# A change to a kernel

A Trainium2 kernel in raw Bass. Each change is traced through the code before it is run; then its result is given, and at the end why.

## The inputs

From the reference program:

~~~python
kernel_name = 'mk_adaln_d1_jaxref_r4_f38356'
_drawn_inputs = setup_inputs
def setup_inputs(seed: int=0):
    np.random.seed(seed)
    _w = jnp.asarray
    def _L0_attn_setup():
        import jax, jax.numpy as jnp
        import numpy as np
        HEADS = 16
        DIM_HEAD = 64
        SCALE = DIM_HEAD ** (-0.5)
        key = jax.random.key(seed)
        k1, k2, k3 = jax.random.split(key, 3)
        B, N, D = (4, 1024, 256)
        inner = HEADS * DIM_HEAD
        x = jax.random.normal(k1, (B, N, D), dtype=jnp.float32)
        w_qkv = jax.random.normal(k2, (D, 3 * inner), dtype=jnp.float32) * D ** (-0.5)
        w_out = jax.random.normal(k3, (inner, D), dtype=jnp.float32) * inner ** (-0.5)
        b_out = jnp.zeros((D,), dtype=jnp.float32)
        return {'x': x, 'w_qkv': w_qkv, 'w_out': w_out, 'b_out': b_out}
    _L0_attn_in = _L0_attn_setup()
    def _L0_ffn_setup():
        import jax, jax.numpy as jnp
        import numpy as np
        B, S, F, E, K = (4, 256, 256, 8, 2)
        H = 4 * F
        key = jax.random.key(seed)
        ks = jax.random.split(key, 7)
        def xavier(k, shape):
            fan_in, fan_out = (shape[-2], shape[-1])
            scale = jnp.sqrt(6.0 / (fan_in + fan_out))
            return jax.random.uniform(k, shape, jnp.float32, -scale, scale)
        return {'x': jax.random.normal(ks[0], (B, S, F), jnp.float32), 'Wg': xavier(ks[1], (F, E)), 'bg': jnp.zeros((E,), jnp.float32), 'W1': xavier(ks[2], (E, F, H)), 'b1': jnp.zeros((E, H), jnp.float32), 'W2': xavier(ks[3], (E, H, F)), 'b2': jnp.zeros((E, F), jnp.float32)}
    _L0_ffn_in = _L0_ffn_setup()
    _L0_c = _w((lambda *s: np.random.randn(*s).astype(np.float32) * 0.05)(1, 256))
    _L0_wmod = _w((lambda *s: np.random.randn(*s).astype(np.float32) * 0.05)(256, 6 * 256) * 256 ** (-0.5))
    _d = {'L0_attn_x': _L0_attn_in['x'], 'L0_attn_w_qkv': _L0_attn_in['w_qkv'], 'L0_attn_w_out': _L0_attn_in['w_out'], 'L0_attn_b_out': _L0_attn_in['b_out'], 'L0_ffn_Wg': _L0_ffn_in['Wg'], 'L0_ffn_bg': _L0_ffn_in['bg'], 'L0_ffn_W1': _L0_ffn_in['W1'], 'L0_ffn_b1': _L0_ffn_in['b1'], 'L0_ffn_W2': _L0_ffn_in['W2'], 'L0_ffn_b2': _L0_ffn_in['b2'], 'L0_c': _L0_c, 'L0_wmod': _L0_wmod}
    _x0 = _d['L0_attn_x']
    _d['L0_attn_x'] = jax.random.normal(jax.random.fold_in(jax.random.key(seed), 1), (1, 4096, 256), dtype=_x0.dtype)
    del _x0
    return _d
def setup_inputs(seed=0):
    import zlib
    import numpy as np
    out = dict(_drawn_inputs(seed))
    spreads = {'L0_attn_b_out': (0.0, 0.32),
     'L0_ffn_bg': (0.0, 0.504),
     'L0_ffn_b1': (0.0, 0.512),
     'L0_ffn_b2': (0.0, 0.417)}
    factors = {}
    for name, (base, spread) in spreads.items():
        noise = np.random.default_rng([zlib.crc32(name.encode()), seed]).standard_normal(out[name].shape)
        drawn = base * np.exp(spread * noise) if base else spread * noise
        out[name] = jnp.asarray(drawn.astype(out[name].dtype))
    for name, factor in factors.items():
        out[name] = (out[name] * factor).astype(out[name].dtype)
    return out
~~~

## The kernel

This version passes the check below. Parts that the changes do not touch are left out, as marked.

~~~python
from contextlib import ExitStack
import concourse.bass as bass
from concourse import mybir
F32 = mybir.dt.float32
F32R = mybir.dt.float32r
BF16 = mybir.dt.bfloat16
F16 = mybir.dt.float16
I32 = mybir.dt.int32
ALU = mybir.AluOpType
ACT = mybir.ActivationFunctionType
AX = mybir.AxisListType.X
P = 128
N = 4096
D = 256
C = D // P
HD = 1024
J = HD // P
DH = 64
TILES = N // P
HALF = N // 2
WHOLE = 12582912.0
ST = 4
SBN = TILES // ST
STOK = ST * P
E = 8
FH = 1024
M = FH // P
GT = 16
GROUPS = TILES // GT
PAIRS = TILES // 2
CH = 4
CHUNKS = TILES // CH
GCH = GT // CH
HB = 3
KR = 4
BT = 384
BI = BT // P
COLS = N // P
META = E + 2
ROW = D + META
MAXB = 128
UNITS = 5
EPS = 1e-5
SCALE = DH ** -0.5
BIG = 3.0e38
def bc(ap, axis, shape):
    return ap.unsqueeze(axis).to_broadcast(shape)
class Link:
    def __init__(self, eng, sem):
        self.eng, self.sem, self.base, self.n = eng, sem, 0, 0
    def link(self, ins):
        self.n += 1
        ins.then_inc(self.sem, 1)
        self.eng.wait_ge(self.sem, self.base + self.n)
    def link_apart(self, ins, turn):
        self.link(ins)
        self.eng.sem_inc(turn, 1)
    def enter(self, reg):
        self.reg = reg
        self.eng.reg_mov(reg, self.base + self.n)
        self.begin()
    def begin(self):
        self.n = 0
        self.base = self.eng.snap(self.reg, min_val=0, max_val=60000)
    def end(self):
        self.eng.reg_add(self.reg, self.reg, self.n)
        self.n = 0
def adaln_block(nc, x, w_qkv, w_out, b_out, Wg, bg, W1, b1, W2, b2, cvec, wmod, out):
    ctx = ExitStack()
    with ctx:
        def sb(name, shape, dt, stack=ctx, side=None):
            return stack.enter_context(nc.sbuf_tensor(name, shape, dt, side=side))
        def sem(name):
            return ctx.enter_context(nc.semaphore(name))
        ps = ctx.enter_context(nc.psum_tensor("ps", [P, 8, 512], F32))
# ... lines 76 to 111 left out
        h_all = sb("h_all", [P, C, N], F32, ab_stack, "right")
        a_stack = ExitStack()
        ctx_acc = sb("ctx_acc", [P, J, DH], F32, a_stack)
        wvT = sb("wvT", [P, J, D], F32, a_stack)
        gate_raw, gate_s, gate_m = (wvT[:, 2 * i:2 * i + 2, :] for i in range(3))
        wout_sb = sb("wout_sb", [P, J, D], F32, a_stack)
        wqk_hi = sb("wqk_hi", [P, C, 2 * HD], F32R, a_stack)
        wqk_lo = sb("wqk_lo", [P, C, 2 * HD], F32R, a_stack)
        xn = sb("xn", [P, ST, D], F32, a_stack)
        ctx_n = xn.rearrange("p t (a e) -> p (t a) e", e=P)
        ln_s = sb("ln_s", [P, TILES, 6], F32, a_stack)
        ln_a = sb("ln_a", [P, TILES, 2], F32, a_stack)
        ln_v = sb("ln_v", [P, TILES], F32, a_stack)
        ln_i = sb("ln_i", [P, TILES], I32, a_stack)
        ln_t = sb("ln_t", [P, TILES], F32, a_stack)
        ln_r = sb("ln_r", [P, TILES], F32, a_stack)
        ln_b = sb("ln_b", [P, TILES], F32, a_stack)
        h_gap = sb("h_gap", [P, 32], F32, a_stack)
        h_q = sb("h_q", [P, HB, 2, C, STOK], F32R, a_stack)
        k_exp = sb("k_exp", [P, 2, STOK], F32, a_stack)
        k_tok = sb("k_tok", [P, KR, ST, P], F32, a_stack)
        q_exp = sb("q_exp", [P, 2, HD], F32, a_stack)
        cw = q_exp.rearrange("p a (j d) -> p (a j) d", d=D)
        q_max = sb("q_max", [P, 2, 2 * J], F32, a_stack)
        q_sum = sb("q_sum", [P, 2, 2 * J], F32, a_stack)
        q_rec = sb("q_rec", [P, 2, 2 * J], F32, a_stack)
        k_blk = sb("k_blk", [P, J], F32, a_stack)
        k_new = sb("k_new", [P, 2, J], F32, a_stack)
        k_alpha = sb("k_alpha", [P, 2, J], F32, a_stack)
        setup_stack = ExitStack()
        wqk_raw = sb("wqk_raw", [P, C, 2 * HD], F32, setup_stack)
        wmod_sb = sb("wmod_sb", [P, C, 6 * D], F32, setup_stack)
        setup_stack.close()
        q_n = sb("q_n", [P, 2, ST, HD], F32, a_stack)
        wv_raw = q_n[:, SBN % 2, 0:C, :]
        a_stack.close()
        b_stack = ExitStack()
        w1_hi = [sb("w1_hi0", [P, C, FH], F32R, b_stack)]
        w1_lo = [sb("w1_lo0", [P, C, FH], F32R, b_stack)]
        w2_hi = [sb("w2_hi0", [P, M, D], F32R, b_stack)]
        w2_lo = [sb("w2_lo0", [P, M, D], F32R, b_stack)]
        w1_raw = sb("w1_raw", [P, C, FH], F32, b_stack)
        w2_raw = sb("w2_raw", [P, M, D], F32, b_stack)
        listed = sb("listed", [P, BI, ROW], F32, b_stack)
        pad = sb("pad", [P, BI, ROW], F32, b_stack)
        bb_stack = ExitStack()
# ... lines 158 to 205 left out
        xrows = nc.dram_tensor("xrows", [N + BT, ROW], F32).ap()
# ... lines 207 to 234 left out
        s_xt = sem("s_xt")
        s_hhi = sem("s_hhi")
        s_hlo = sem("s_hlo")
        s_hlo0 = sem("s_hlo0")
        s_modg = sem("s_modg")
        s_kt = sem("s_kt")
        s_nm = sem("s_nm")
        s_ke = sem("s_ke")
        s_al = sem("s_al")
        s_kT = sem("s_kT")
        s_ctx = sem("s_ctx")
# ... lines 246 to 301 left out
        s_f2 = sem("s_f2")
        s_y = sem("s_y")
        s_added = sem("s_added")
        s_done = sem("s_done")
        s_turn = sem("s_turn")
        s_turn_dve = sem("s_turn_dve")
        s_turn_pe = sem("s_turn_pe")
        s_turn_act = sem("s_turn_act")
        s_turn_pool = sem("s_turn_pool")
        s_dve = sem("s_dve")
        s_pool = sem("s_pool")
        FOUR = 4
        ONE = 1
        THREE = 3
        DMA3 = 48
        CONSTS = 8
        IOTAS = 5
        KT, TR, CX = 4, 6, 7
        LN_OF = (0, 1, 1, 2, 2, 3, 3, 3)
        KN = SBN * J
        LAST = KN - J
        EARLY, DONE = J - 4, J - 2
        AT, IX, RT, LG = 0, 3, 4, 6
        AHEAD = 3
        RK0 = GT * E
        MA, MB, MG, MW = 4, 5, 4, 6
        XTB, Y0, Y2 = 4, 6, 3
        XT0 = (4, 6, 0)
        x_t = x.rearrange("a (t p) d -> p (a t) d", p=P)
        out_t = out[0:N, :].rearrange("(t p) d -> p t d", p=P)
        def xt_bank(s, c):
            return (TR, CX)[c] if s == 1 else 2 + c if s == 0 else c
        def three_terms(pairs):
            ops = [(a, b) for (ah, al), (bh, bl) in pairs for a, b in ((ah, bh), (ah, bl), (al, bh))]
            return [(a, b, i == 0, i == len(ops) - 1) for i, (a, b) in enumerate(ops)]
        def products(n):
            if n >= LAST + 2:
                return (n - 2,)
            if n == LAST + 1:
                return (n - 3, n - 2)
            return (n - 4, n - 3) if n >= 4 and n % 2 == 0 else ()
        def paired(m):
            return m < LAST
        def after(eng, sem_, count):
            if count > 0:
                eng.wait_ge(sem_, count)
        def block_numbers(eng, name):
            regs = [eng.alloc_register(f"plan{i}_{name}") for i in range(2 * E)]
            eng.reg_load(regs, plan[0:1, :])
            return regs
        def experts(eng, regs, body):
            for e in range(E):
                three = eng.snap(regs[e], min_val=1, max_val=2)
                two = eng.snap(regs[E + e], min_val=1, max_val=N // P // 2)
                body(e, e % 2, three, two, e == E - 1)
        def block_counter(eng, name):
            reg = eng.alloc_register(name)
            eng.reg_mov(reg, 0)
            return reg
        def now(eng, reg):
            return eng.snap(reg, min_val=0, max_val=MAXB)
        block = ctx.enter_context(nc.Block())
        @block.sync
        def _(sp):
            def wait_reg(s, value):
                sp.wait_ge(s, value)
                sp.sem_inc(s_turn, 1)
# ... lines 369 to 391 left out
            sp.wait_ge(s_qn, TILES)
            sp.wait_ge(s_al, KN)
            def load_weights(e):
                sp.dma_start(w1_raw[:, :, :], W1[e, :, :].rearrange("(c p) n -> p c n", p=P)).then_inc(s_w1raw, 16)
                sp.dma_start(w2_raw[:, :, :], W2[e, :, :].rearrange("(m p) n -> p m n", p=P)).then_inc(s_w2raw, 16)
            def store_x1(c):
                sp.wait_ge(s_x1, (c + 1) * CH)
                sp.dma_start(out_t[:, c * CH:(c + 1) * CH, :], x_all[:, c * CH:(c + 1) * CH, :]).then_inc(s_xo[c], 16)
            xrows_t = xrows[0:N, :].rearrange("(t p) d -> p t d", p=P)
            def store_rows(c):
                sp.wait_ge(s_x1, (c + 1) * CH)
                sp.dma_start(xrows_t[:, c * CH:(c + 1) * CH, 0:D], x_all[:, c * CH:(c + 1) * CH, :]).then_inc(s_xr, 16)
            def store_weights(g):
                sp.wait_ge(s_wts, g + 1)
                sp.dma_start(xrows_t[:, g * GT:(g + 1) * GT, D:ROW], meta[:, g * GT:(g + 1) * GT, :]).then_inc(s_xr, 16)
# ... lines 407 to 428 left out
        def _(pool):
            pool.memset(ident[:, :], 0.0).then_inc(s_pool, 1)
            pool.memset(before_bf[:, :], 1.0).then_inc(s_pool, 1)
            pool.wait_ge(s_pool, 2)
            pool.affine_select(out=ident[:, :], in_=ident[:, :], compare_op=ALU.not_equal, fill=1.0,
                               base=0, pattern=[[-1, P]], channel_multiplier=1).then_inc(s_const, 1)
            pool.affine_select(out=before_bf[:, :], in_=before_bf[:, :], compare_op=ALU.is_gt, fill=0.0,
                               base=0, pattern=[[1, P]], channel_multiplier=-1).then_inc(s_const, 1)
            pool.memset(ones_bf[:, :], 1.0).then_inc(s_const, 1)
            pool.memset(mean_w[:, :], 1.0 / D).then_inc(s_const, 1)
            pool.iota(lane[:, :], pattern=[[-1, E]], base=E, channel_multiplier=0,
                      allow_small_or_imprecise_dtypes=True).then_inc(s_const, 1)
            pool.iota(list_start[:, :], pattern=[[N, E]], base=0, channel_multiplier=0,
                      allow_small_or_imprecise_dtypes=True).then_inc(s_const, 1)
            pool.iota(list_next[:, :], pattern=[[N, E]], base=0, channel_multiplier=0,
                      allow_small_or_imprecise_dtypes=True).then_inc(s_const, 1)
            pool.memset(ctx_acc[:, :, :], 0.0).then_inc(s_const, 1)
            def w_low_k(c):
                pool.wait_ge(s_whqk, 2 * C + c + 1)
                pool.tensor_tensor(wqk_lo[:, c, HD:2 * HD], wqk_raw[:, c, HD:2 * HD], wqk_hi[:, c, HD:2 * HD].bitcast(F32), ALU.subtract).then_inc(s_wlk, 1)
            for c in range(C):
                w_low_k(c)
            def h_lo(s, c):
                pool.wait_ge(s_hhi, s * C + (c + 1))
                pool.tensor_tensor(h_q[:, s % HB, 1, c, :], h_all[:, c, s * STOK:(s + 1) * STOK], h_q[:, s % HB, 0, c, :].bitcast(F32), ALU.subtract).then_inc(s_hlo, 1)
            def q_norm(s, i):
                pool.wait_ge(s_qr, s * ST + (i + 1))
                after(pool, s_ctx, (s - 1) * J)
                split = s == SBN - 1 and i == ST - 1
                for half in range(2) if split else (None,):
                    hs = slice(half * J, (half + 1) * J) if split else slice(0, 2 * J)
                    ins = pool.tensor_tensor(q_n[:, s % 2, i, :].rearrange("p (h d) -> p h d", d=DH)[:, hs, :],
                                             q_exp[:, i % 2, :].rearrange("p (h d) -> p h d", d=DH)[:, hs, :],
                                             bc(q_rec[:, i % 2, hs], 2, [P, hs.stop - hs.start, DH]), ALU.mult)
                    ins.then_inc(s_qh if half == 0 else s_qn, 1)
            for s in range(-1, SBN - 1):
                q_norm(s + 1, 0)
                if s + 2 < SBN:
                    for c in range(C):
# ... lines 468 to 471 left out
            pool.wait_ge(s_acc, KN)
            pool.wait_ge(s_al, KN)
            pool.wait_ge(s_fold, 1)
            pool.iota(token_of[:, :], pattern=[[P, TILES]], base=-HALF, channel_multiplier=1,
                      allow_small_or_imprecise_dtypes=True).then_inc(s_iota, 1)
            pool.iota(iota_lo[:, :], pattern=[[1, P]], base=0, channel_multiplier=0,
                      allow_small_or_imprecise_dtypes=True).then_inc(s_iota, 1)
            pool.iota(iota_hi[:, :], pattern=[[1, E * COLS]], base=0, channel_multiplier=0,
                      allow_small_or_imprecise_dtypes=True).then_inc(s_iota, 1)
            pool.iota(place_of[:, :, :], pattern=[[0, E], [P, COLS]], base=0, channel_multiplier=1,
                      allow_small_or_imprecise_dtypes=True).then_inc(s_iota, 1)
            pool.iota(pad_row[:, :].rearrange("p (a b) -> p a b", b=BI), pattern=[[0, E * COLS // BI + 1], [P, BI]], base=HALF,
                      channel_multiplier=1, allow_small_or_imprecise_dtypes=True).then_inc(s_iota, 1)
            pool.wait_ge(s_whi, 2)
            pool.tensor_tensor(w1_lo[0][:, :, :], w1_raw[:, :, :], w1_hi[0][:, :, :].bitcast(F32), ALU.subtract)
# ... lines 487 to 507 left out
            def gather(col, n, units=BI):
                pool.wait_ge(s_meta, n + ONE)
                pool.wait_ge(s_bt, n + BI - 1)
                pool.sem_inc(s_turn_pool, 1)
                pool.tensor_copy(gid[:, :], ids[:, bass.ds(col, BI)]).then_inc(s_gid, 1)
                pool.wait_ge(s_gid, n - 1)
                pool.sem_inc(s_turn_pool, 1)
                for i in range(units):
                    pool.indirect_dma_start(listed[:, i, :], None, xrows[:, :],
                                            bass.IndirectOffsetOnAxis(ap=gid[:, i:i + 1], axis=0)).then_inc(s_rows, 16)
            def rows_of(col, gv, size):
                pool.wait_ge(s_added, now(pool, u) * 16 + DMA3)
                pool.sem_inc(s_turn_pool, 1)
                pool.tensor_copy(y_id[:, 0:size], ids[:, bass.ds(col, size)]).then_inc(s_yid, 1)
                pool.wait_ge(s_yid, gv + 1)
            def scatter(gv, size):
                for i in range(size):
                    pool.wait_ge(s_y, gv * 3 + (i + 1 + THREE))
                    pool.sem_inc(s_turn_pool, 1)
                    pool.indirect_dma_start(out[:, :], bass.IndirectOffsetOnAxis(ap=y_id[:, i:i + 1], axis=0),
                                            y[:, i if size == 3 else BI + i, :], None, compute_op=ALU.add).then_inc(s_added, 16)
                pool.reg_add(u, u, size)
# ... lines 530 to 535 left out
                def ahead(j):
                    over = j // nb
                    col = e * COLS + 2 * j + three
                    if last:
                        pool.reg_mov(at, col * (1 - over))
                    else:
                        pool.reg_mov(at, col + over * (COLS - 2 * nb - three) + j // (nb + 1))
                    return pool.snap(at, min_val=0, max_val=E * COLS - 1)
# ... lines 544 to 563 left out
        def _(act):
            act.sem_inc(s_gelu, FOUR)
            def h_hi(s, c):
# ... lines 567 to 570 left out
                bank = xt_bank(s, c)
                hi = act.activation(h_q[:, s % HB, 0, c, :], ps[:, bank, :], ACT.Identity, bias=modc[:, 0, c:c + 1],
                                    scale=modc[:, 1, c:c + 1])
                if s == 0:
                    hi.then_inc(s_hhi, 1)
                    return
                act.activation(h_all[:, c, s * STOK:(s + 1) * STOK], ps[:, bank, :], ACT.Identity, bias=modc[:, 0, c:c + 1],
                               scale=modc[:, 1, c:c + 1]).then_inc(s_hhi, 1)
            def norm_x(s, tiles=range(ST)):
                if 0 in tiles:
                    act.wait_ge(s_ln, LN_OF[s] + 1)
                    after(act, s_xt, s * C)
                for t in tiles:
                    n = s * ST + t
                    last = act.activation(xn[:, t, :], x_all[:, n, :], ACT.Identity, bias=ln_b[:, n:n + 1], scale=ln_r[:, n:n + 1])
                if ST - 1 in tiles:
                    last.then_inc(s_xn, 1)
            def q_e(s, i):
                act.wait_ge(s_qs, s * ST + (i + 1))
                act.activation(q_exp[:, i % 2, :], q_exp[:, i % 2, :], ACT.Exp, scale=SCALE).then_inc(s_qe, 1)
            def k_ev(n):
                act.wait_ge(s_kT, n + 1)
                after(act, s_ctx, n - KR + 1)
                act.activation(k_tok[:, n % KR, :, :].rearrange("p t e -> p (t e)"), ps[:, TR, :], ACT.Copy).then_inc(s_kev, 1)
            def k_e(n):
                s, j = divmod(n, J)
                act.wait_ge(s_nm, n + 1)
                after(act, s_kT, n - 1)
                act.activation(k_exp[:, n % 2, :], ps[:, KT + n % 2, :], ACT.Exp, bias=k_new[:, s % 2, j:j + 1]).then_inc(s_ke, 1)
                after(act, s_acc, n - 2 * J + 1)
                act.activation(k_alpha[:, s % 2, j:j + 1], k_new[:, 1 - s % 2, j:j + 1], ACT.Exp, scale=-1.0,
                               bias=k_new[:, s % 2, j:j + 1]).then_inc(s_al, 1)
            act.wait_ge(s_cTc, 1)
            act.activation(silu_t[:, :], silu_c[:, :], ACT.Exp, scale=-1.0).then_inc(s_silu_e, 1)
            def w_high(half, c):
                col = slice(half * 512, (half + 1) * 512)
                act.activation(wqk_hi[:, c, col], wqk_raw[:, c, col], ACT.Copy).then_inc(s_whqk, 1)
            act.wait_ge(s_wq[0], 16)
            w_high(0, 0)
            w_high(0, 1)
            norm_x(0)
            act.wait_ge(s_wq[1], 16)
            w_high(1, 0)
            w_high(1, 1)
            act.wait_ge(s_modr, 1)
            for c in range(C):
                h_hi(0, c)
            act.wait_ge(s_wk, 16)
            for c in range(C):
                act.activation(wqk_hi[:, c, HD:2 * HD], wqk_raw[:, c, HD:2 * HD], ACT.Copy).then_inc(s_whqk, 1)
# ... lines 621 to 628 left out
            def wv_half(half):
                act.wait_ge(s_wvT, half + 1)
                act.activation(wvT[:, 4 * half:4 * half + 4, :].rearrange("p j f -> p (j f)"),
                               ps[:, 2 * half:2 * half + 2, :].rearrange("p b f -> p (b f)"), ACT.Copy).then_inc(s_wvTc, 1)
# ... lines 633 to 664 left out
            def w_part(par, n):
                if n < 2:
                    act.activation(w1_hi[par][:, n, :], w1_raw[:, n, :], ACT.Copy).then_inc(s_whi, 1)
                else:
                    m = slice((n - 2) * 4, (n - 2) * 4 + 4)
                    act.activation(w2_hi[par][:, m, :], w2_raw[:, m, :], ACT.Copy).then_inc(s_whi, 1)
            def copy_T(q):
                act.wait_ge(s_rT, q + 1)
                after(act, s_lg, q - 1)
                act.activation(x1T[:, q % 2, :], ps[:, RT + q % 2, :], ACT.Copy).then_inc(s_rTc, 1)
            def soft(g):
                act.wait_ge(s_lgs, g + 1)
                act.activation(probs[:, :, :], logit[:, :, :], ACT.Exp).then_inc(s_pe, 1)
            def lo_hot(c, ks=range(2)):
                g, cc = divmod(c, GCH)
                act.wait_ge(s_lohi, g + 1)
                after(act, s_idx, c - GCH + 1)
                for k in ks:
                    for i in range(CH):
                        act.activation(at_lo[:, cc, k, i, :], iota_lo[:, :], ACT.Abs, scale=-1.0, bias=spot_lo[:, g, k, cc * CH + i:cc * CH + i + 1]).then_inc(s_abs, 1)
                act.wait_ge(s_abs, (c * 2 + len(ks)) * CH)
                one = at_lo[:, cc, 0:len(ks), :, :].rearrange("p k i c -> p (k i c)")
                act.activation(one, one, ACT.Relu, scale=-1.0, bias=1.0).then_inc(s_loA, 1)
            act.wait_ge(s_const, CONSTS)
            act.wait_ge(s_iota, IOTAS)
# ... lines 690 to 713 left out
            def block_full(n, units):
                act.wait_ge(s_bt, n + BI)
                for c in range(C):
                    act.activation(xT_full[:, c, 0:units * P], ps[:, XTB + c, 0:units * P], ACT.Identity,
                                   bias=modc[:, 2, c:c + 1], scale=modc[:, 3, c:c + 1]).then_inc(s_bfull, 1)
            for i in range(BI):
                act.wait_ge(s_bt, i + 1)
                for c in range(C):
                    act.activation(xT_full[:, c, i * P:(i + 1) * P], ps[:, XT0[i] + c, 0:P], ACT.Identity,
                                   bias=modc[:, 2, c:c + 1], scale=modc[:, 3, c:c + 1]).then_inc(s_bfull, 1)
            w = block_counter(act, "w_act")
            def expert(e, par, three, two, last):
                def rows_block(size, parts):
                    T = size * P
# ... lines 728 to 734 left out
                    for k in range(M // 2):
                        act.wait_ge(s_f1, gv * 4 + (k + 1))
                        for m in (2 * k, 2 * k + 1):
                            src = ps[:, k, (m % 2) * T:(m % 2 + 1) * T] if size == 2 else ps[:, m % 4, 0:T]
                            ins = act.activation(hid[:, m, 0:T], src, ACT.Gelu_apprx_tanh, bias=b1_col[:, e, m:m + 1])
                        ins.then_inc(s_gelu, 1)
                        act.wait_ge(s_gelu, gv * 4 + (k + 1 + FOUR))
# ... lines 742 to 756 left out
        def _(dve):
# ... lines 758 to 762 left out
            def first_root(r, v, i):
                link(dve.tensor_scalar(i, v.bitcast(I32), 1, None, ALU.logical_shift_right))
                link(dve.tensor_scalar(r.bitcast(I32), i, -1.0, float(0x5f3759df), ALU.mult, ALU.add))
            def better_root(r, v, t):
                link(dve.tensor_tensor(t, r, r, ALU.mult))
                link(dve.scalar_tensor_tensor(t, t, -0.5, v, ALU.mult, ALU.mult))
                link(dve.scalar_tensor_tensor(r, t, 1.5, r, ALU.add, ALU.mult))
            def inverse_root(r, v, i, t):
                first_root(r, v, i)
                for _ in range(3):
                    better_root(r, v, t)
            def ln_stats(tiles):
                for t in tiles:
                    if t % ST == 0:
                        dve.wait_ge(s_x[t // ST], 16)
                    last = dve.bn_stats(ln_s[:, t, :], x_all[:, t, :])
                return last
            def ln_var(sbs):
                r = slice(sbs[0] * ST, (sbs[-1] + 1) * ST)
                for t in range(r.start, r.stop):
                    last = dve.bn_aggr(ln_a[:, t, :], ln_s[:, t, :])
                link(last)
                link(dve.tensor_scalar(ln_v[:, r], ln_a[:, r, 1], EPS, None, ALU.add))
                first_root(ln_r[:, r], ln_v[:, r], ln_i[:, r])
            def ln_root(sbs):
                r = slice(sbs[0] * ST, (sbs[-1] + 1) * ST)
                better_root(ln_r[:, r], ln_v[:, r], ln_t[:, r])
            def ln_shift(sbs):
                r = slice(sbs[0] * ST, (sbs[-1] + 1) * ST)
                dve.scalar_tensor_tensor(ln_b[:, r], ln_a[:, r, 0], -1.0, ln_r[:, r], ALU.mult, ALU.mult).then_inc(s_ln, 1)
            def ln_finish(sbs):
                ln_var(sbs)
                for _ in range(3):
                    ln_root(sbs)
                ln_shift(sbs)
            def q_a(s, i):
                n = s * ST + i
                dve.wait_ge(s_q, n + 1)
                after(dve, s_qn, n - 1)
                b = (i % 2) * 2
                q = ps[:, b:b + 2, :].rearrange("p b (h d) -> p (b h) d", d=DH)
                link(dve.tensor_reduce(q_max[:, i % 2, :], q, AX, ALU.max))
                dve.tensor_tensor(q_exp[:, i % 2, :].rearrange("p (h d) -> p h d", d=DH), q,
                                  bc(q_max[:, i % 2, :], 2, [P, 2 * J, DH]), ALU.subtract).then_inc(s_qs, 1)
            def q_b(s, i):
                dve.wait_ge(s_qe, s * ST + (i + 1))
                link(dve.tensor_reduce(q_sum[:, i % 2, :], q_exp[:, i % 2, :].rearrange("p (h d) -> p h d", d=DH), AX, ALU.add))
                dve.reciprocal(q_rec[:, i % 2, :], q_sum[:, i % 2, :]).then_inc(s_qr, 1)
            def w_low(n):
                dve.wait_ge(s_whqk, n + 1)
                col = slice((n // C) * 512, (n // C + 1) * 512)
                dve.tensor_tensor(wqk_lo[:, n % C, col], wqk_raw[:, n % C, col], wqk_hi[:, n % C, col].bitcast(F32), ALU.subtract).then_inc(s_wlqk, 1)
            def h_0(c):
                dve.wait_ge(s_hhi, c + 1)
                link(dve.tensor_scalar(h_all[:, c, 0:STOK], ps[:, xt_bank(0, c), :], modc[:, 1, c:c + 1], modc[:, 0, c:c + 1], ALU.mult, ALU.add))
                dve.tensor_tensor(h_q[:, 0, 1, c, :], h_all[:, c, 0:STOK], h_q[:, 0, 0, c, :].bitcast(F32), ALU.subtract).then_inc(s_hlo0, 1)
            dve.wait_ge(s_cT, 1)
            dve.tensor_copy(b1_col[:, :, :].rearrange("p e m -> p (e m)"), ps[:, 0, 64:128])
            dve.tensor_copy(silu_c[:, :], ps[:, 0, 0:C]).then_inc(s_cTc, 1)
            dve.wait_ge(s_silu_e, 1)
            link(dve.tensor_scalar(silu_t[:, :], silu_t[:, :], 1.0, None, ALU.add))
            link(dve.reciprocal(silu_t[:, :], silu_t[:, :]))
            link(dve.tensor_tensor(silu_c[:, :], silu_c[:, :], silu_t[:, :], ALU.mult))
            dve.tensor_copy(silu_b[:, :, :], bc(silu_c[:, :], 2, [P, C, P])).then_inc(s_silu, 1)
            link(ln_stats(range(ST)))
            ln_finish((0,))
            link(dve.memset(k_new[:, 1, :], BIG))
            w_low(0)
            w_low(1)
            dve.wait_ge(s_mod, 1)
            link(dve.tensor_copy(modc[:, 0:2, :].rearrange("p k c -> p (k c)"), ps[:, MA, 0:2 * C]))
            dve.tensor_scalar(modc[:, 1, :], modc[:, 1, :], 1.0, None, ALU.add).then_inc(s_modr, 1)
            w_low(2)
            w_low(3)
            dve.wait_ge(s_modr, 1)
            h_0(0)
            h_0(1)
            link(ln_stats(range(ST, 3 * ST)))
            q_a(0, 0)
            ln_finish((1, 2))
            q_a(0, 1)
            q_b(0, 0)
            dve.wait_ge(s_mod, 2)
            dve.tensor_copy(modc[:, 2:4, :].rearrange("p k c -> p (k c)"), ps[:, MB, 0:2 * C]).then_inc(s_modc, 1)
            q_a(0, 2)
            q_b(0, 1)
            dve.wait_ge(s_const, CONSTS)
            def gate_mod():
                dve.wait_ge(s_modc, 1)
                link(dve.tensor_scalar(modc[:, 3, :], modc[:, 3, :], 1.0, None, ALU.add))
                dve.tensor_copy(shift_b[:, :, :], bc(modc[:, 2, :], 2, [P, C, P]))
                dve.wait_ge(s_small, 48)
                dve.tensor_tensor(wg_mod[:, :, :], wg_raw[:, :, :], bc(modc[:, 3, :], 2, [P, C, E]), ALU.mult).then_inc(s_wgm, 1)
            def gate_size():
                dve.wait_ge(s_modg, 1)
                dve.tensor_scalar(gate_s[:, :, :], gate_raw[:, :, :], 0.0, 2.0, ALU.is_ge, ALU.mult)
                link(dve.tensor_scalar(gate_m[:, :, :], gate_raw[:, :, :], -1.0, None, ALU.mult))
                link(dve.tensor_tensor(gate_m[:, :, :], gate_m[:, :, :], gate_raw[:, :, :], ALU.max))
            def gate_sign():
                link(dve.tensor_scalar(gate_m[:, :, :], gate_m[:, :, :], 0.25, None, ALU.max))
                link(dve.scalar_tensor_tensor(gates[:, :, :], gate_s[:, :, :], 1.0, gate_m[:, :, :], ALU.subtract, ALU.mult))
                dve.wait_ge(s_small, 48)
                dve.tensor_tensor(bo_bc[:, :], bo_bc[:, :], gates[:, 0, :], ALU.mult).then_inc(s_gate, 1)
# ... lines 866 to 879 left out
                if n == 15:
                    ln_var((5, 6, 7))
                if n == 17:
                    ln_root((5, 6, 7))
                    ln_root((5, 6, 7))
                if n == 19:
                    ln_root((5, 6, 7))
                    ln_shift((5, 6, 7))
                if n == 21:
                    gate_size()
                if n == 23:
                    gate_sign()
                if n == 59:
                    gate_mod()
            def k_m(n):
                s, j = divmod(n, J)
                dve.wait_ge(s_kt, n + 1)
                after(dve, s_al, n - J + 1)
                link(dve.tensor_reduce(k_blk[:, j:j + 1], ps[:, KT + n % 2, :], AX, ALU.max, negate=True))
                dve.tensor_tensor(k_new[:, s % 2, j:j + 1], k_new[:, 1 - s % 2, j:j + 1], k_blk[:, j:j + 1], ALU.min).then_inc(s_nm, 1)
            def acc(n):
                s, j = divmod(n, J)
                dve.wait_ge(s_ctx, n - n % 2 + 2 if paired(n) else n + 1)
                dve.wait_ge(s_al, n + 1)
                after(dve, s_acc, n - J + 1)
                dve.scalar_tensor_tensor(ctx_acc[:, j, :], ctx_acc[:, j, :], k_alpha[:, s % 2, j:j + 1], ps[:, CX, (n % 2) * DH:(n % 2 + 1) * DH], ALU.mult, ALU.add).then_inc(s_acc, 1)
            def ctx_norm(first_j, end_j):
                js = slice(first_j, end_j)
                dve.wait_ge(s_acc, LAST + end_j)
                link(dve.tensor_reduce(k_sum[:, js], ctx_acc[:, js, :], AX, ALU.add))
                link(dve.reciprocal(k_rec[:, js], k_sum[:, js]))
                dve.wait_ge(s_zero, 1)
                for h in range(2):
                    r = slice(h * DH, (h + 1) * DH)
                    last = dve.tensor_tensor(ctx_n[r, js, r], ctx_acc[r, js, :], bc(k_rec[r, js], 2, [DH, end_j - first_j, DH]), ALU.mult)
                last.then_inc(s_ctxn, 1)
            def add_bias(t):
                dve.wait_ge(s_gate, 1)
                dve.wait_ge(s_xn, t // ST + 1)
                dve.tensor_tensor(x_all[:, t, :], x_all[:, t, :], bo_bc[:, :], ALU.add).then_inc(s_bo, 1)
# ... lines 920 to 969 left out
            def stats(q):
                for t in (2 * q, 2 * q + 1):
                    last = dve.bn_stats(bn_s[:, t, :], x_all[:, t, :])
                last.then_inc(s_stat, 1)
            def gathered(q):
                dve.wait_ge(s_stat, q + 1)
                for t in (2 * q, 2 * q + 1):
                    last = dve.bn_aggr(bn_a[:, t, :], bn_s[:, t, :])
                return last
            def residual(q):
                dve.wait_ge(s_at, q + 1)
                dve.tensor_tensor(x_all[:, 2 * q:2 * q + 2, :], ps[:, AT + q % 3, :].rearrange("p (i d) -> p i d", d=D),
                                  x_all[:, 2 * q:2 * q + 2, :], ALU.add).then_inc(s_x1, 2)
                if q % (GT // 2):
                    dve.wait_ge(s_x1, 2 * q)
                    stats(q - 1)
                    if q % (GT // 2) > 1:
                        gathered(q - 2)
            def spread(g):
                dve.wait_ge(s_x1, (g + 1) * GT)
                end = (g + 1) * GT // 2
                stats(end - 1)
                gathered(end - 2)
                link(gathered(end - 1))
            def root(g):
                r = slice(g * GT, (g + 1) * GT)
                link(dve.tensor_scalar(bn_v[:, r], bn_a[:, r, 1], EPS, None, ALU.add))
                inverse_root(meta[:, r, E], bn_v[:, r], bn_i[:, r], bn_t[:, r])
                dve.scalar_tensor_tensor(meta[:, r, E + 1], bn_a[:, r, 0], -1.0, meta[:, r, E], ALU.mult, ALU.mult)
            shape = [P, GT, E]
            def scale(g):
                r = slice(g * GT, (g + 1) * GT)
                dve.wait_ge(s_lg, (g + 1) * GT // 2)
                link(dve.tensor_tensor(logit[:, :, :], ps[:, LG + g, 0:GT * E].rearrange("p (t e) -> p t e", e=E),
                                       bc(meta[:, r, E], 2, shape), ALU.mult))
                link(dve.tensor_tensor(logit[:, :, :], logit[:, :, :], bc(bg_bc[:, :], 1, shape), ALU.add))
                link(dve.tensor_reduce(red[:, :], logit[:, :, :], AX, ALU.max))
                dve.tensor_tensor(logit[:, :, :], logit[:, :, :], bc(red[:, :], 2, shape), ALU.subtract).then_inc(s_lgs, 1)
                dve.wait_ge(s_lgs, g + 1)
            def first(g):
                link(dve.scalar_tensor_tensor(cand[:, :, :], logit[:, :, :], 0.0, bc(lane[:, :], 1, shape), ALU.is_equal, ALU.mult))
                link(dve.tensor_reduce(red[:, :], cand[:, :, :], AX, ALU.max))
                link(dve.tensor_tensor(pick[:, 0, :, :], cand[:, :, :], bc(red[:, :], 2, shape), ALU.is_equal))
                link(dve.scalar_tensor_tensor(rest[:, :, :], pick[:, 0, :, :], -BIG, logit[:, :, :], ALU.mult, ALU.add))
                link(dve.tensor_reduce(red[:, :], rest[:, :, :], AX, ALU.max))
            def second(g):
                link(dve.tensor_tensor(cand[:, :, :], rest[:, :, :], bc(red[:, :], 2, shape), ALU.is_equal))
                link(dve.tensor_tensor(cand[:, :, :], cand[:, :, :], bc(lane[:, :], 1, shape), ALU.mult))
                link(dve.tensor_reduce(red[:, :], cand[:, :, :], AX, ALU.max))
                link(dve.tensor_tensor(pick[:, 1, :, :], cand[:, :, :], bc(red[:, :], 2, shape), ALU.is_equal))
                dve.tensor_tensor(chosen_bf[:, g, 0:GT, :], pick[:, 0, :, :], pick[:, 1, :, :], ALU.add).then_inc(s_ch, 1)
                dve.wait_ge(s_ch, g + 1)
            def weigh(g):
                r = slice(g * GT, (g + 1) * GT)
                dve.wait_ge(s_pe, g + 1)
                link(dve.tensor_reduce(total[:, :], probs[:, :, :], AX, ALU.add))
                link(dve.tensor_tensor(cand[:, :, :], probs[:, :, :], chosen_bf[:, g, 0:GT, :], ALU.mult))
                link(dve.tensor_reduce(red[:, :], cand[:, :, :], AX, ALU.add))
                link(dve.scalar_tensor_tensor(red[:, :], total[:, :], 1e-8, red[:, :], ALU.mult, ALU.add))
                link(dve.reciprocal(red[:, :], red[:, :]))
                dve.tensor_tensor(meta[:, r, 0:E], cand[:, :, :], bc(red[:, :], 2, shape), ALU.mult).then_inc(s_wts, 1)
            def place(g):
                dve.wait_ge(s_rk, g + 1)
                link(dve.tensor_tensor(spot[:, :, :], ps[:, LG + g, RK0:RK0 + GT * E].rearrange("p (t e) -> p t e", e=E),
                                       bc(list_next[:, :], 1, shape), ALU.add))
                link(dve.tensor_tensor(list_next[:, :], list_next[:, :], ps[:, LG + g, RK0 + GT * E:RK0 + (GT + 1) * E], ALU.add))
                link(dve.tensor_tensor(spot_e[:, :, :, :], bc(spot[:, :, :], 1, [P, 2, GT, E]), pick[:, :, :, :], ALU.mult))
                link(dve.tensor_reduce(spot_k[:, :, :], spot_e[:, :, :, :], AX, ALU.add))
                link(dve.tensor_scalar(spot_t[:, :, :], spot_k[:, :, :], 1.0 / P, -0.5 * (P - 1) / P, ALU.mult, ALU.add))
                link(dve.tensor_scalar(spot_hi[:, g, :, :], spot_t[:, :, :], WHOLE, WHOLE, ALU.add, ALU.subtract))
                dve.scalar_tensor_tensor(spot_lo[:, g, :, :], spot_hi[:, g, :, :], -float(P), spot_k[:, :, :], ALU.mult, ALU.add).then_inc(s_lohi, 1)
                dve.wait_ge(s_lohi, g + 1)
            def count_blocks():
                link(dve.tensor_scalar(counts_f[:, :], counts_f[:, :], float(P - 1), None, ALU.add))
                link(dve.tensor_copy(counts[:, :], counts_f[:, :]))
                link(dve.tensor_scalar(units[:, :], counts[:, :], P.bit_length() - 1, None, ALU.arith_shift_right))
                link(dve.tensor_scalar(units[:, :], units[:, :], UNITS, None, ALU.max))
                link(dve.tensor_scalar(parity[:, :], units[:, :], UNITS + 1, None, ALU.is_equal))
                link(dve.tensor_tensor(units[:, :], units[:, :], parity[:, :], ALU.add))
                link(dve.tensor_scalar(parity[:, :], units[:, :], 1, None, ALU.bitwise_and))
                link(dve.tensor_scalar(wide[:, :], parity[:, :], -1, 2, ALU.mult, ALU.add))
                link(dve.scalar_tensor_tensor(units[:, :], wide[:, :], -3.0, units[:, :], ALU.mult, ALU.add))
                dve.tensor_scalar(narrow[:, :], units[:, :], 1, None, ALU.arith_shift_right).then_inc(s_counts, 1)
            def hi_hot(c, ks=range(2)):
                g, cc = divmod(c, GCH)
                after(dve, s_idx, c - GCH + 1)
                for k in ks:
                    for i in range(CH):
                        last = dve.tensor_scalar(at_hi[:, cc, k, i, :], iota_hi[:, :], spot_hi[:, g, k, cc * CH + i:cc * CH + i + 1],
                                                 token_of[:, c * CH + i:c * CH + i + 1], ALU.is_equal, ALU.mult)
                    last.then_inc(s_hiD, 1)
            def lo_hot(c, k):
                g, cc = divmod(c, GCH)
                after(dve, s_idx, c - GCH + 1)
                for i in range(CH):
                    last = dve.tensor_scalar(at_lo[:, cc, k, i, :], iota_lo[:, :], spot_lo[:, g, k, cc * CH + i:cc * CH + i + 1], None, ALU.is_equal)
                last.then_inc(s_loD, 1)
            dve.wait_ge(s_bo, TILES)
            dve.wait_ge(s_const, CONSTS)
            for q in range(PAIRS):
# ... lines 1070 to 1074 left out
                if q == 10:
                    scale(0)
                    first(0)
                if q == 11:
# ... lines 1079 to 1089 left out
            root(1)
            scale(1)
            first(1)
            second(1)
# ... lines 1094 to 1114 left out
            def block_parts(n, units):
                r = slice(0, units * P)
                for c in range(C):
                    dve.wait_ge(s_bfull, n * C + ((BI - 1) * C + c + 1))
                    link(dve.tensor_copy(xT_hi[:, c, r], xT_full[:, c, r]))
                    last = dve.tensor_tensor(xT_lo[:, c, r], xT_full[:, c, r], xT_hi[:, c, r].bitcast(F32), ALU.subtract)
                last.then_inc(s_blo, 1)
            def normalize(i):
                return dve.tensor_scalar(listed[:, i, 0:D], listed[:, i, 0:D], listed[:, i, D + E:D + E + 1],
                                         listed[:, i, D + E + 1:D + E + 2], ALU.mult, ALU.add)
            def take(n, units):
                dve.wait_ge(s_rows, now(dve, got) * 16)
                dve.tensor_copy(y_next[:, :, :], listed[:, :, D:D + E]).then_inc(s_meta, 1)
                normalize(0)
                normalize(1).then_inc(s_norm, 1 + BI - units)
            def take_third():
                normalize(2).then_inc(s_norm, 1)
            def unit_parts(i, c):
                r = slice(i * P, (i + 1) * P)
                dve.wait_ge(s_bfull, i * C + (c + 1))
                link(dve.tensor_copy(xT_hi[:, c, r], xT_full[:, c, r]))
                return dve.tensor_tensor(xT_lo[:, c, r], xT_full[:, c, r], xT_hi[:, c, r].bitcast(F32), ALU.subtract)
# ... lines 1137 to 1152 left out
            def expert(e, par, three, two, last_expert):
                def w_low_part(n):
                    dve.wait_ge(s_whi, now(dve, w) * 4 + (n + 1 + FOUR))
                    if n < 2:
                        return dve.tensor_tensor(w1_lo[1 - par][:, n, :], w1_raw[:, n, :], w1_hi[1 - par][:, n, :].bitcast(F32), ALU.subtract)
                    m = slice((n - 2) * 4, (n - 2) * 4 + 4)
                    return dve.tensor_tensor(w2_lo[1 - par][:, m, :], w2_raw[:, m, :], w2_hi[1 - par][:, m, :].bitcast(F32), ALU.subtract)
                def rows_block(size, parts):
                    T = size * P
# ... lines 1162 to 1182 left out
                    def rows_out(i):
                        dve.wait_ge(s_f2, gv * 3 + (i + 1 + THREE))
                        bank = Y2 if i == 2 else Y0 + i
                        slot = i if size == 3 else BI + i
                        link(dve.tensor_tensor(y[:, slot, :], ps[:, bank, 0:D], b2_bc[:, e, :], ALU.add))
                        dve.scalar_tensor_tensor(y[:, slot, :], y[:, slot, :], y_w[:, i, e:e + 1], gates[:, 1, :], ALU.mult, ALU.mult).then_inc(s_y, 1 if i < size - 1 else BI - i)
# ... lines 1189 to 1210 left out
        def _(pe):
# ... lines 1212 to 1216 left out
            def modulation(bank, ks):
                for n, k in enumerate(ks):
                    for c2 in range(C):
                        for c in range(C):
                            last = pe.matmul(ps[:, bank, n * C + c2:n * C + c2 + 1], wmod_sb[:, c, k * D + c2 * P:k * D + (c2 + 1) * P],
                                             silu_c[:, c:c + 1], start=c == 0, stop=c == C - 1)
                return last
            def x_T(s):
                pe.wait_ge(s_xn, s + 1)
                if s >= 2:
                    pe.wait_ge(s_qs, (s - 1) * ST + 1)
                for c in range(C):
                    for t in range(ST):
                        last = pe.transpose(ps[:, xt_bank(s, c), t * P:(t + 1) * P], xn[:, t, c * P:(c + 1) * P], ident[:, :])
                    last.then_inc(s_xt, 1)
            def q_mm(s, i, halves=(0, 1)):
                n = s * ST + i
                if 0 in halves:
                    if i == 0:
                        after(pe, s_hlo, s * C)
                    if i == 2 and 1 <= s < SBN - 1:
                        pe.wait_ge(s_hhi, (s + 2) * C)
                    after(pe, s_qs, n - 1)
                b = (i % 2) * 2
# ... lines 1241 to 1255 left out
            for half, h_low, c, w_low in steps:
                if h_low:
                    pe.wait_ge(s_hlo0, c + 1)
                else:
                    pe.wait_ge(s_hhi, c + 1)
                    pe.wait_ge(s_wlqk, half * C + c + 1)
                w = (wqk_hi, wqk_lo)[w_low]
# ... lines 1263 to 1280 left out
            def k_mm(n):
                s, j = divmod(n, J)
                after(pe, s_ke, n - 1)
                col = slice(HD + j * P, HD + (j + 1) * P)
                for w, a, st, sp_ in three_terms([((wqk_hi[:, c, col], wqk_lo[:, c, col]), (h_q[:, s % HB, 0, c, :], h_q[:, s % HB, 1, c, :])) for c in range(C)]):
                    last = pe.matmul(ps[:, KT + n % 2, :], w, a, start=st, stop=sp_)
                last.then_inc(s_kt, 1)
            def k_T(n):
                pe.wait_ge(s_ke, n + 1)
                if n == 0:
                    pe.wait_ge(s_hhi, 2 * C)
                after(pe, s_kev, n)
                for t in range(ST):
                    last = pe.transpose(ps[:, TR, t * P:(t + 1) * P], k_exp[:, n % 2, t * P:(t + 1) * P], ident[:, :])
                last.then_inc(s_kT, 1)
            def c_mm(n):
# ... lines 1297 to 1305 left out
                for t in range(ST):
                    for h in range(2):
                        r = slice(h * DH, (h + 1) * DH)
                        last = pe.matmul(ps[r, CX, (n % 2) * DH:(n % 2 + 1) * DH], k_tok[:, n % KR, t, r], q_n[:, s % 2, t, j * P + h * DH:j * P + (h + 1) * DH],
                                         start=t == 0, stop=t == ST - 1, tile_position=(0, h * DH))
                if not paired(n):
                    last.then_inc(s_ctx, 1)
# ... lines 1313 to 1340 left out
            def out_weights(js):
                for j in js:
                    pe.wait_ge(s_ctxn, 1 if j < EARLY else 2 if j < DONE else 3)
                    last = pe.matmul(ps[:, j // 2, (j % 2) * D:(j % 2 + 1) * D], ctx_n[:, j, :], wout_sb[:, j, :], start=True, stop=True)
                    if j % 2:
                        last.then_inc(s_cw, 1)
# ... lines 1347 to 1369 left out
            def attend(q):
                after(pe, s_x1, 2 * q - 4)
                for i in range(2):
                    t = 2 * q + i
                    for c in range(C):
                        last = pe.matmul(ps[:, AT + q % 3, i * D:(i + 1) * D], h_all[:, c, t * P:(t + 1) * P], fold[:, c, :],
                                         start=c == 0, stop=c == C - 1)
                last.then_inc(s_at, 1)
            def rows_T(q):
                pe.wait_ge(s_x1, 2 * q + 2)
                after(pe, s_rTc, q - 1)
                for i in range(2):
                    for c in range(C):
                        last = pe.transpose(ps[:, RT + q % 2, i * D + c * P:i * D + (c + 1) * P],
                                            x_all[:, 2 * q + i, c * P:(c + 1) * P], ident[:, :])
                last.then_inc(s_rT, 1)
            def logits(q):
                g, n = divmod(q, GT // 2)
                pe.wait_ge(s_rTc, q + 1)
                for i in range(2):
                    for c in range(C):
                        last = pe.matmul(ps[:, LG + g, (2 * n + i) * E:(2 * n + i + 1) * E],
                                         x1T[:, q % 2, i * D + c * P:i * D + (c + 1) * P], wg_mod[:, c, :],
                                         start=c == 0, stop=c == C - 1)
                last.then_inc(s_lg, 1)
            def ranks(g):
                pe.wait_ge(s_ch, g + 1)
                pe.matmul(ps[:, LG + g, RK0:RK0 + (GT + 1) * E], before_bf[:, :], chosen_bf[:, g, :, :], start=True, stop=False)
                for i in range(GT):
                    last = pe.matmul(ps[:, LG + g, RK0 + (i + 1) * E:RK0 + (GT + 1) * E], ones_bf[:, :],
                                     bc(chosen_bf[:, g, i, :], 1, [P, GT - i, E]), start=False, stop=i == GT - 1)
                last.then_inc(s_rk, 1)
# ... lines 1402 to 1432 left out
            def block_T(n, units=BI):
                pe.wait_ge(s_norm, n * 2 + (BI - 1))
                for i in range(units):
                    if i == 2:
                        pe.wait_ge(s_norm, n * 2 + BI)
                    for c in range(C):
                        last = pe.transpose(ps[:, XTB + c, i * P:(i + 1) * P], listed[:, i, c * P:(c + 1) * P], ident[:, :])
                last.then_inc(s_bt, 1)
# ... lines 1441 to 1446 left out
            def expert(e, par, three, two, last_expert):
                def first(gv, size):
                    T = size * P
# ... lines 1450 to 1462 left out
                def second(gv, size, i, chunks):
                    bank = Y2 if i == 2 else Y0 + i
                    if 0 in chunks and i == 2:
                        pe.wait_ge(s_gelu, gv * 4 + (M // 2 + FOUR))
                    r = slice(i * P, (i + 1) * P)
                    for m in chunks:
                        if i == 0 and m % 2 == 0:
                            pe.wait_ge(s_hid, gv * 4 + (m // 2 + 1 + FOUR))
                        for a, w_, st, sp_ in three_terms([((hid_hi[:, m, r], hid_lo[:, m, r]), (w2_hi[par][:, m, :], w2_lo[par][:, m, :]))]):
                            last = pe.matmul(ps[:, bank, 0:D], a, w_, start=m == 0 and st, stop=m == M - 1 and sp_)
                    if M - 1 in chunks:
                        last.then_inc(s_f2, 1 if i < size - 1 else BI - i)
# ... lines 1475 to 1505 left out
_INS = ['L0_attn_x', 'L0_attn_w_qkv', 'L0_attn_w_out', 'L0_attn_b_out', 'L0_ffn_Wg', 'L0_ffn_bg', 'L0_ffn_W1',
        'L0_ffn_b1', 'L0_ffn_W2', 'L0_ffn_b2', 'L0_c', 'L0_wmod']
def kernel(**inputs):
# ... lines 1509 to 1514 left out
    for name in _INS:
        a = _np.ascontiguousarray(inputs[name])
        arrays[f"in_{name}"] = a
        args.append(nc.dram_tensor(f"in_{name}", a.shape, _mybir.dt.from_np(a.dtype), kind="ExternalInput").ap())
    args.append(nc.dram_tensor("out", (N + BT, D), _mybir.dt.float32, kind="ExternalOutput").ap())
# ... lines 1520 to 1523 left out
~~~

## The check

Each version is built for the chip and then run in the instruction-level simulator with its race detector on. The run must end, and the outputs must be finite and agree with the reference within bounds. A version can fail by a data race, a semaphore race, a deadlock, NaN or inf, wrong values, a read of memory that it has not written, or a refusal by the build. The simulator fills memory that was never written with NaN and refuses most reads of bytes that still belong to an earlier tile.

## Change 1, to the kernel above

~~~diff
--- before.py
+++ after.py
@@ -135,8 +135,7 @@
         q_max = sb("q_max", [P, 2, 2 * J], F32, a_stack)
         q_sum = sb("q_sum", [P, 2, 2 * J], F32, a_stack)
         q_rec = sb("q_rec", [P, 2, 2 * J], F32, a_stack)
-        k_blk = sb("k_blk", [P, J], F32, a_stack)
-        k_new = sb("k_new", [P, 2, J], F32, a_stack)
+        k_low = sb("k_low", [P, 2, J, 2], F32, a_stack)
         k_alpha = sb("k_alpha", [P, 2, J], F32, a_stack)
         setup_stack = ExitStack()
         wqk_raw = sb("wqk_raw", [P, C, 2 * HD], F32, setup_stack)
@@ -446,6 +445,7 @@
             def w_low_k(c):
                 pool.wait_ge(s_whqk, 2 * C + c + 1)
                 pool.tensor_tensor(wqk_lo[:, c, HD:2 * HD], wqk_raw[:, c, HD:2 * HD], wqk_hi[:, c, HD:2 * HD].bitcast(F32), ALU.subtract).then_inc(s_wlk, 1)
+            pool.wait_ge(s_hlo0, C)
             for c in range(C):
                 w_low_k(c)
             def h_lo(s, c):
@@ -596,10 +596,10 @@
                 s, j = divmod(n, J)
                 act.wait_ge(s_nm, n + 1)
                 after(act, s_kT, n - 1)
-                act.activation(k_exp[:, n % 2, :], ps[:, KT + n % 2, :], ACT.Exp, bias=k_new[:, s % 2, j:j + 1]).then_inc(s_ke, 1)
+                act.activation(k_exp[:, n % 2, :], ps[:, KT + n % 2, :], ACT.Exp, bias=k_low[:, s % 2, j, 0:1]).then_inc(s_ke, 1)
                 after(act, s_acc, n - 2 * J + 1)
-                act.activation(k_alpha[:, s % 2, j:j + 1], k_new[:, 1 - s % 2, j:j + 1], ACT.Exp, scale=-1.0,
-                               bias=k_new[:, s % 2, j:j + 1]).then_inc(s_al, 1)
+                act.activation(k_alpha[:, s % 2, j:j + 1], k_low[:, 1 - s % 2, j, 0:1], ACT.Exp, scale=-1.0,
+                               bias=k_low[:, s % 2, j, 0:1]).then_inc(s_al, 1)
             act.wait_ge(s_cTc, 1)
             act.activation(silu_t[:, :], silu_c[:, :], ACT.Exp, scale=-1.0).then_inc(s_silu_e, 1)
             def w_high(half, c):
@@ -826,7 +826,7 @@
             dve.tensor_copy(silu_b[:, :, :], bc(silu_c[:, :], 2, [P, C, P])).then_inc(s_silu, 1)
             link(ln_stats(range(ST)))
             ln_finish((0,))
-            link(dve.memset(k_new[:, 1, :], BIG))
+            link(dve.memset(k_low[:, 1, :, :], BIG))
             w_low(0)
             w_low(1)
             dve.wait_ge(s_mod, 1)
@@ -895,8 +895,8 @@
                 s, j = divmod(n, J)
                 dve.wait_ge(s_kt, n + 1)
                 after(dve, s_al, n - J + 1)
-                link(dve.tensor_reduce(k_blk[:, j:j + 1], ps[:, KT + n % 2, :], AX, ALU.max, negate=True))
-                dve.tensor_tensor(k_new[:, s % 2, j:j + 1], k_new[:, 1 - s % 2, j:j + 1], k_blk[:, j:j + 1], ALU.min).then_inc(s_nm, 1)
+                link(dve.tensor_reduce(k_low[:, 1 - s % 2, j, 1:2], ps[:, KT + n % 2, :], AX, ALU.max, negate=True))
+                dve.tensor_reduce(k_low[:, s % 2, j, 0:1], k_low[:, 1 - s % 2, j, :], AX, ALU.min).then_inc(s_nm, 1)
             def acc(n):
                 s, j = divmod(n, J)
                 dve.wait_ge(s_ctx, n - n % 2 + 2 if paired(n) else n + 1)
~~~

### Trace

1. The hunks, in order.
 - Hunk 1: removes `k_blk` [P, J] and `k_new` [P, 2, J] and adds `k_low` [P, 2, J, 2], F32, in `a_stack`. Later allocations are `k_alpha`, the setup tensors and `q_n`.
 - Hunk 2: adds `pool.wait_ge(s_hlo0, C)` on Pool before the two `w_low_k` calls.
 - Hunk 3: ACT `k_e` takes its biases and its alpha input from `k_low[:, parity, j, 0:1]`.
 - Hunk 4: the BIG memset covers `k_low[:, 1, :, :]`, 16 elements per partition.
 - Hunk 5: `k_m` reduces PSUM bank KT + n % 2 into `k_low[:, 1 - s % 2, j, 1:2]`, then min-reduces the pair `k_low[:, 1 - s % 2, j, :]` into `k_low[:, s % 2, j, 0:1]` and increments `s_nm`.

2. Hunk 1, size. The old tensors take 8·4 + 16·4 = 96 bytes per partition and the new one takes 32·4 = 128, so growth is 32 bytes. The total cannot be formed because the earlier allocations (lines 76 to 111) are left out. Growth is small.

3. Hunk 1, placement. Does the shift alter an overlay? Relative to the start of `a_stack`, `ctx_acc` to `wqk_lo` fill bytes 0 to 51200 and `xn` runs to 55296, all ahead of `k_low`. The printed `b_stack` tensors are four of 8192 bytes, two raw tensors of 8192 and two of 3192, ending at 55544. They lie over unchanged addresses. After `k_low`, `wqk_raw` (16384 bytes) and `wmod_sb` (12288) start where `q_n` starts, because `setup_stack.close()` precedes `q_n`. Both move together, so `wqk_raw` still coincides with `q_n[:, 0]`. The `bb_stack` tensors are left out. Their relation to a boundary moved by 32 bytes stays unseen, and no printed line shows a new overlap.

4. Hunk 2, can the new Pool wait be met? `s_hlo0` is raised once per `h_0(c)` on DVE, so it reaches 2 = C after `h_0(1)`. Before that DVE waits for `s_cT`, `s_silu_e`, `s_x[0]`, `s_whqk` 1 to 4, `s_mod` 1, `s_modr` and `s_hhi` 1 and 2. Does any of these need Pool's `w_low_k`? Its only increment is `s_wlk`. The following `w_low_k(0)` already waits for `s_whqk` >= 2·2 + 0 + 1 = 5. The fifth increment is the K-half activation, which ACT issues after `act.wait_ge(s_modr, 1)` and after `h_hi(0, 0)` and `h_hi(0, 1)`. Pool's old wait therefore already stood behind `s_modr`, `s_mod`, `s_whqk` 4 and the two `s_hhi` increments. These are the things `h_0` needs. After `s_modr`, DVE has only `w_low(2)`, `w_low(3)`, `h_0(0)` and `h_0(1)` before the count is 2, and none waits for `s_wlk`.

5. Pool work needed by others before this point. The eight `s_const` increments and `ident`, which the PE transposes use, are issued ahead of the new wait. `h_lo` and `q_norm` come after it, as they came after `s_whqk` 5 before. PE's first steps take `s_hlo0` from DVE, not `s_hlo` from Pool. The PE lines between are partly left out. A PE wait for `s_wlk` ahead of `modulation` or `x_T(0)` would contradict `s_whqk` 5 being reachable at all. The wait adds no cycle.

6. Is the wait a semaphore race? Only DVE's `h_0` raises `s_hlo0` in the printed code, by 1 twice. The threshold 2 is the full count, and both PE and Pool only read it. No clear is printed.

7. Hunk 4, first trip. The memset writes all of `k_low[:, 1, :, :]` with BIG and goes through `link`, so DVE waits for its completion. For n = 0: s = 0, j = 0. The first reduce writes `k_low[:, 1, 0, 1]` = -max(block) over BIG. `link` waits for it. The second reduce reads `k_low[:, 1, 0, 0:2]` = {BIG, -max} and writes `k_low[:, 0, 0, 0]` = min of the two = -max. `k_low[:, 0, :, :]` is not initialised. Is any of it read early? At s = 0 only plane 1 is read by the reduce, and ACT reads plane 0 element 0 after `s_nm` >= 1. No unwritten byte is read.

8. Second trip over the plane, n = 8 (s = 1, j = 0). `after(dve, s_al, 1)` holds DVE until the alpha of block 0 is done. The first reduce writes `k_low[:, 0, 0, 1]`, the first write of that element. The second reads `k_low[:, 0, 0, 0:2]` = {running value from n = 0, new block} and writes `k_low[:, 1, 0, 0]`. The old running value there was BIG and was read by ACT in `k_e(0)`, which `s_al` >= 1 covers. Element 1 of plane 0 was written just before, behind `link`. The second reduce has no `negate`, so the sign is kept.

9. Middle and last trips. n = 37: s = 4, j = 5. DVE waits for `s_al` >= 30, the alpha of n = 29 (s = 3, j = 5). That alpha read plane 0 (`1 - 3 % 2`) and plane 1 of j = 5. Block 37 writes plane 1 element 1 and plane 0 element 0, both free. The last, n = 63 (s = 7, j = 7), waits for `s_al` >= 56, reads plane 0 and writes plane 1 element 0. The recurrence is new[s] = min(new[s-1], -max) each time, as the old `tensor_tensor` gave.

10. Same-engine dependence. The Trainium skill's Vector engine page says the DRAIN emitted after every DVE op does not make a same-engine read-after-write safe and that a semaphore does. The scratch write is covered by `link`. The running value written by `k_m(n-8)` is read by the second reduce of `k_m(n)`. It is covered by `s_al` >= n - 7, since ACT raised that count after waiting for `s_nm` >= n - 7. The scratch slot is reused after 16 blocks, behind the same chain.

11. Hunk 3, ACT reads. `k_e(n)` waits for `s_nm` >= n + 1, which the second reduce raises, then reads `k_low[:, s % 2, j, 0:1]` and `k_low[:, 1 - s % 2, j, 0:1]`. Can DVE write either while ACT reads? Block n + 8 writes plane `s % 2` element 1 and plane `1 - s % 2` element 0, after `s_al` >= n + 1. The exponential into `k_exp` is issued before the alpha, and the skill's PSUM page calls the ScalarE queue strict FIFO. The alpha's count is the one DVE waits for, and both old reads rested on it. DVE work for other j touches other bytes.

12. Legality. Each bias is a [P, 1] F32 operand from partition 0. The pair input is 2 contiguous F32 elements in SBUF, the output is [P, 1], and input and output lie in different planes, so they never overlap. The PSUM reduce has one tensor input. Addresses are multiples of 4. `ALU.min` in a free-axis reduce is an ordinary ALU operation in F32; the Trainium skill does not say anything against it. PSUM bank release is unchanged: `k_mm(n)` waits for `s_ke` >= n - 1, and `k_e` follows `s_nm`, hence the reduce.

13. Weighing. No printed line gives a certain or possible fault. The riskiest new access is the second reduce's read of `k_low[:, 1 - s % 2, j, :]`, whose scratch element was written one instruction before. `link(dve.tensor_reduce(...))` closes it, and `after(dve, s_al, n - J + 1)` closes the running element. What remains is the unseen overlay under `bb_stack` and the space left. The forecast is a pass.

Verdict before the run: it passes the check (chance of passing: 91 in 100).

### Result

The version passed the check.

## Why change 1 passed

A near version failed with a data race:

~~~text
PsumBankConflict: PSUM bank conflict (core 0): DVE WRITE(ps) and the earlier PE WRITE(ps) both use PSUM bank 7, partitions 0-31, and nothing orders them: the earlier instruction is PE instruction #171 and engine DVE is only synchronized with PE instructions through #160.
Prior Instruction I-7681 :  PE Matmult out=[dt.float32@ps_set+3584:[[4096, 64], [1, 64]]] in=[dt.float32@q_n_set+3072:[[8192, 128], [1, 64]], dt.float32@k_tok_set+384:[[2048, 128], [1, 64]]] start_tensor_calc=False stop_tensor_calc=True tile_size=(128, 64) tile_position=(0, 0) 
[cut]
~~~

From that version to this one (the hunks that bear on the fault; 2 others are left out):

~~~diff
--- before.py
+++ after.py
@@ -136,5 +136,5 @@
         q_sum = sb("q_sum", [P, 2, 2 * J], F32, a_stack)
         q_rec = sb("q_rec", [P, 2, 2 * J], F32, a_stack)
-        k_new = sb("k_new", [P, 2, J], F32, a_stack)
+        k_low = sb("k_low", [P, 2, J, 2], F32, a_stack)
         k_alpha = sb("k_alpha", [P, 2, J], F32, a_stack)
         setup_stack = ExitStack()
@@ -317,5 +317,4 @@
         IOTAS = 5
         KT, TR, CX = 4, 6, 7
-        KB = 2 * DH
         LN_OF = (0, 1, 1, 2, 2, 3, 3, 3)
         KN = SBN * J
@@ -897,9 +896,6 @@
                 dve.wait_ge(s_kt, n + 1)
                 after(dve, s_al, n - J + 1)
-                if n == 0:
-                    dve.wait_ge(s_hhi, 2 * C)
-                k_blk = ps[:, CX, KB + j:KB + j + 1]
-                link(dve.tensor_reduce(k_blk, ps[:, KT + n % 2, :], AX, ALU.max, negate=True))
-                dve.tensor_tensor(k_new[:, s % 2, j:j + 1], k_blk, k_new[:, 1 - s % 2, j:j + 1], ALU.min).then_inc(s_nm, 1)
+                link(dve.tensor_reduce(k_low[:, 1 - s % 2, j, 1:2], ps[:, KT + n % 2, :], AX, ALU.max, negate=True))
+                dve.tensor_reduce(k_low[:, s % 2, j, 0:1], k_low[:, 1 - s % 2, j, :], AX, ALU.min).then_inc(s_nm, 1)
             def acc(n):
                 s, j = divmod(n, J)
~~~

The easiest place to break is the scratch block maximum in `k_m`. It is written one DVE instruction before it is read, while PE may be in a later matmul. `link(dve.tensor_reduce(k_low[:, 1 - s % 2, j, 1:2], ...))` puts the scratch in SBUF and makes DVE wait for its completion. The second reduce then reads a complete pair. The running element of that pair comes from block n - 8, and `after(dve, s_al, n - J + 1)` covers it.

The near version kept the same value in `ps[:, CX, KB + j:KB + j + 1]`, which is bank 7, columns 128 to 135. The message names PE #171, which writes `ps_set+3584`. That is bank 7 column 0, and with `k_tok` offset 384 it is likely the last h = 0 matmul of `c_mm(0)`. The DVE write is likely the reduce of a following `k_m`.

The columns differ but the bank is shared, and DVE was synchronized only through PE #160. `s_kt` orders DVE after `k_mm` and the PE work before it, not after a `c_mm` that PE issues later. The rule is in the message and on the skill's PSUM page: accesses by two engines to one bank and quadrant must be ordered.

Here `k_m` touches PSUM only to read KT + n % 2, banks 4 and 5. That read comes after `s_kt`, and `s_ke` keeps it ahead of reuse.

On a chip. No chip run of this version is shown, and a pass in the simulator leaves that open.

The trace in hindsight. The forecast was right. Steps 7 to 11 decided it: the linked scratch write, the plane parity, and the `s_al` count that covers both the running element and ACT's reads. The recounted values hold: 96 to 128 bytes, 51200, 55296, 55544, `s_whqk` 5, and `s_al` 30 and 56.

Step 3 left the `bb_stack` overlay open, and step 5 reasoned around left-out PE lines. For this build and simulator run, the pass settles space, the overlay and the absence of a deadlock from the new Pool wait. It also settles that the build accepts a `min` reduce, on which step 12 had no page to cite.

To carry over. When a scratch value of one engine changes its home, check which other engine uses the new bank or bytes and which wait orders the two. In PSUM, disjoint columns of one bank still need that order.
